# A change to a kernel

A Trainium2 kernel in raw Bass. Each change is traced through the code before it is run; then its result is given, and at the end why.

## The inputs

From the reference program:

~~~python
kernel_name = 'mk_adaln_d2_jaxref_r8_d7e0b1'
~~~

The reference program's inputs, by name, type and shape:

~~~text
L0_attn_x: float32 [1, 2048, 128]
L0_attn_W_q: float32 [128, 128]
L0_attn_W_dkv: float32 [128, 32]
L0_attn_W_uk: float32 [32, 128]
L0_attn_W_uv: float32 [32, 128]
L0_attn_W_o: float32 [128, 128]
L0_attn_ln_gamma: float32 [32]
L0_attn_ln_beta: float32 [32]
L0_ffn_Wr: float32 [8, 128]
L0_ffn_W1: float32 [8, 128, 512]
L0_ffn_W2: float32 [8, 512, 128]
L0_c: float32 [1, 128]
L0_wmod: float32 [128, 768]
L1_attn_Wq: float32 [16, 8, 8]
L1_attn_Wk: float32 [16, 8, 8]
L1_attn_Wv: float32 [16, 8, 8]
L1_attn_Wo: float32 [128, 128]
L1_ffn_gate_w: float32 [8, 128]
L1_ffn_expert_gate: float32 [8, 352, 128]
L1_ffn_expert_up: float32 [8, 352, 128]
L1_ffn_expert_down: float32 [8, 128, 352]
L1_ffn_shared_gate: float32 [352, 128]
L1_ffn_shared_up: float32 [352, 128]
L1_ffn_shared_down: float32 [128, 352]
L1_c: float32 [1, 128]
L1_wmod: float32 [128, 768]
~~~

## The kernel

This version passes the check below. Parts that the changes do not touch are left out, as marked.

~~~python
import numpy as np
import concourse.bass as bass
from concourse import mybir
from concourse.alu_op_type import AluOpType as ALU
from contextlib import ExitStack
from itertools import accumulate
from collections import namedtuple
F32 = mybir.dt.float32
BF = mybir.dt.bfloat16
U32 = mybir.dt.uint32
I32 = mybir.dt.int32
ACT = mybir.ActivationFunctionType
AX = mybir.AxisListType
P = 128
T = 2048
D = 128
H, HD = 16, 8
TILES = T // P
CH = 512
NC4 = T // CH
TPC = CH // P
# ... lines 22 to 24 left out
EPS = 1e-5
NEG = -1e30
SCALE = float(1 / np.sqrt(np.float32(HD)))
GH = 4
NG = H // GH
SHIFT0 = 96
MXBUF = 3
# ... lines 32 to 35 left out
C_ID, C_MN, C_MT, C_UP, C_BD, C_I8, C_IT, C_TH, C_IL, C_TK, C_TR, C_W = 0, 128, 256, 384, 512, 640, 648, 688, 704, 832, 864, 904
ROW = D + 2
# ... lines 38 to 64 left out
    at = [i for i, m in enumerate(tiles) if paired(m)]
# ... lines 66 to 78 left out
def schedule():
    base = max_order()
# ... lines 81 to 86 left out
    free = [0.0] * MXBUF
# ... lines 88 to 94 left out
    while k < len(base) or s < NST or norms:
        b = len(rot) % MXBUF
        if norms and norms[0][0] <= pe or (k == len(base) and s == NST):
            _, kind, x = norms.pop(0)
# ... lines 99 to 113 left out
        if k < len(base):
            kind, x = base[k]
# ... lines 116 to 169 left out
ORDER, ROT, _ = schedule()
# ... lines 171 to 179 left out
class Count:
    def __init__(self, sem):
        self.sem, self.value = sem, 0
# ... lines 183 to 185 left out
def open_first(nc, m, dram):
    with ExitStack() as ctx:
        sb = lambda n, s, d=F32: ctx.enter_context(nc.sbuf_tensor(n, s, d))
        free_q, free_k = (t[1][:].bitcast(F32).rearrange("p j t -> p (j t)") for t in (m.QS, m.KS))
        xn, hT = free_q[:, 0:T].rearrange("p (b d) -> p b d", d=D), free_q[:, T:2 * T]
# ... lines 191 to 198 left out
        ln = LayerNorm(nc, ctx, m, 0, xn)
        parts, bank = m.parts, m.bank
# ... lines 201 to 223 left out
        with nc.Block() as block:
# ... lines 225 to 253 left out
            def _(pe):
                def turn(c):
                    if c >= 2:
                        pe.wait_ge(ht_ready, c - 1)
                    ln.wait_chunk(pe, c)
                    for t4 in range(TPC):
                        mm = pe.transpose(bank[1 + c % 2][:, t4 * P:(t4 + 1) * P], xn[:, c * TPC + t4], m.consts[:, C_ID:C_ID + P])
                    mm.then_inc(turned, 1)
# ... lines 262 to 304 left out
                pe.wait_ge(ht_ready, NC4)
# ... lines 306 to 326 left out
            def _(act):
                def turned_out(c):
                    if c == 0:
                        act.wait_ge(modc_ready.sem, 5)
                    act.wait_ge(turned, c + 1)
                    act.activation(hT[:, cols(c)], bank[1 + c % 2], ACT.Identity, bias=m.modc[:, 0:1], scale=m.modc[:, 1:2]).then_inc(ht_ready, 1)
# ... lines 333 to 344 left out
                def v_rows(c):
                    act.wait_ge(v_ready, c + 1)
                    act.copy(m.vall[:, c * TPC:(c + 1) * TPC], bank[VBANK[c]].rearrange("p (b d) -> p b d", d=D)).then_inc(v_out, 1)
                act.wait_ge(mod_loaded, 16)
# ... lines 349 to 362 stand in the diff
                act.activation(root[:], a[:], ACT.Sqrt).then_inc(lat_root, 1)
                hi(0)
                for c in range(NC4):
                    act.wait_ge(latT_turned, c + 1)
                    act.activation(latT[:, cols(c)], bank[1 + c % 2][0:LAT], ACT.Identity, bias=m.lngb[:, 1:2],
                                   scale=m.lngb[:, 0:1]).then_inc(latT_ready, 1)
# ... lines 369 to 380 left out
            def _(v):
                def rope(n):
# ... lines 383 to 386 left out
                    v.tensor_tensor(tmp[n % 2][:, 0], product(n), cosT[:, cols(c)], ALU.mult).then_inc(cos_done, 1)
                    v.tensor_tensor(tmp[n % 2][:, 1], rotated(n), sinT[:, cols(c)], ALU.mult).then_inc(proj_used, 1)
                    if n % 2 == 0:
                        add_turned(v, n)
                def residue(n):
# ... lines 392 to 395 left out
                    v.tensor_tensor(res[n % 2][:], qf[n % 2][:], parts[i][:, 0, cols(c)], ALU.subtract).then_inc(r_done, 1)
                def chunk_in(c):
                    v.wait_ge(x_loaded[c], 16)
# ... lines 399 to 405 stand in the diff
                v.wait_ge(cols_ready, 1)
                v.tensor_copy(m.modc[:], bank[0][:, 0:8]).then_inc(modc_ready.sem, 1)
                v.wait_ge(modc_ready.sem, modc_ready.next())
                for i in (1, 3, 5, 7):
                    v.tensor_scalar(m.modc[:, i:i + 1], m.modc[:, i:i + 1], 1.0, None, ALU.add).then_inc(modc_ready.sem, 1)
                chunk_in(2)
                invert(1)
                chunk_in(3)
                invert(2)
                invert(3)
                v.wait_ge(pack_loaded, 32)
                for src, dst in ((m.wq, m.wqr), (m.wuk, m.wukr)):
                    v.tensor_scalar(dst[:, 0:P // 2], src[:, P // 2:P], -1., None, ALU.mult).then_inc(weights_ready, 1)
                    v.tensor_copy(dst[:, P // 2:P], src[:, 0:P // 2]).then_inc(weights_ready, 1)
                v.tensor_copy(m.identb[:], m.consts[:, C_ID:C_ID + P]).then_inc(weights_ready, 1)
# ... lines 421 to 423 left out
                for i in range(3):
                    v.tensor_tensor(m.w1bd[:, i].rearrange("p (h e) -> p h e" if i == 2 else "p (e h) -> p h e", e=HD),
                                    m.consts[:, C_BD:C_BD + P].rearrange("p (h e) -> p h e", e=HD),
                                    m.w1small[:, i:i + 1, :].to_broadcast([P, H, HD]), ALU.mult).then_inc(weights_ready, 1)
# ... lines 428 to 432 left out
                v.tensor_reduce(mean[:], lat, AX.X, ALU.add).then_inc(chain.sem, 1)
                v.wait_ge(chain.sem, chain.next())
                v.tensor_scalar(mean[:], mean[:], 1 / LAT, None, ALU.mult).then_inc(chain.sem, 1)
                v.wait_ge(chain.sem, chain.next())
                v.tensor_tensor(cen, lat, mean[:].unsqueeze(2).to_broadcast([P, TILES, LAT]), ALU.subtract).then_inc(chain.sem, 1)
                v.wait_ge(chain.sem, chain.next())
                v.tensor_tensor(sq, cen, cen, ALU.mult).then_inc(chain.sem, 1)
                v.wait_ge(chain.sem, chain.next())
                v.tensor_reduce(a[:], sq, AX.X, ALU.add).then_inc(chain.sem, 1)
                v.wait_ge(chain.sem, chain.next())
                v.tensor_scalar(a[:], a[:], 1 / LAT, EPS, ALU.mult, ALU.add).then_inc(lat_var, 1)
# ... lines 444 to 447 left out
                v.tensor_tensor(latn[:], cen, y[:].unsqueeze(2).to_broadcast([P, TILES, LAT]), ALU.mult).then_inc(latn_ready, 1)
# ... lines 449 to 454 left out
                v.tensor_scalar(s2, g2, 0., 2., ALU.is_ge, ALU.mult).then_inc(gates.sem, 1)
                v.wait_ge(gates.sem, gates.next())
                v.tensor_scalar(s2, s2, -1., None, ALU.add).then_inc(gates.sem, 1)
                v.wait_ge(gates.sem, gates.next())
                v.tensor_tensor(g2, g2, s2, ALU.mult).then_inc(gates.sem, 1)
# ... lines 460 to 462 left out
                v.tensor_tensor(g2, g2, s2, ALU.mult).then_inc(gates.sem, 1)
                v.wait_ge(gates.sem, gates.next())
                for l in range(2):
                    v.tensor_tensor(m.wo[l], m.wo[l], m.gates[:, 2 * l], ALU.mult).then_inc(weights_ready, 1)
            @block.gpsimd
            def _(g):
                for z, rows in enumerate((m.KS[0], m.QS[0])):
                    g.memset(rows[64:P].bitcast(F32), 0.).then_inc(pool_set, 1)
# ... lines 471 to 475 left out
                for n in range(NS + 1):
                    if n < NS and n % 2:
                        add_turned(g, n)
                    if n:
                        i, c = steps[n - 1]
                        g.wait_ge(mid_done, n)
                        g.tensor_tensor(parts[i][:, 2, cols(c)], res[(n - 1) % 2][:], parts[i][:, 1, cols(c)], ALU.subtract).then_inc(lo_done, 1)
def reciprocal_root(v, act_done, count, a, root, y, t):
    v.wait_ge(act_done[0], act_done[1])
    v.reciprocal(y, root).then_inc(count.sem, 1)
    v.wait_ge(count.sem, count.next())
    v.tensor_tensor(t, y, y, ALU.mult).then_inc(count.sem, 1)
    v.wait_ge(count.sem, count.next())
    v.tensor_tensor(t, t, a, ALU.mult).then_inc(count.sem, 1)
    v.wait_ge(count.sem, count.next())
    v.tensor_scalar(t, t, -.5, 1.5, ALU.mult, ALU.add).then_inc(count.sem, 1)
# ... lines 492 to 540 stand in the diff
        hT, xn, got = sb("hT", [P, T]), sb("xn", [P, TILES, D]), m.back
        res = [sb(f"res{i}", [P, CH]) for i in range(2)]
        ln = LayerNorm(nc, ctx, m, 2, xn)
        parts, bank = m.parts, m.bank
        steps = [(i, c) for c in range(NC4) for i in range(2)]
# ... lines 546 to 556 stand in the diff
                        sp.wait_ge(lo_done, 2 * c + i + 1)
                        store(sp, m, 1, dram, i, cols(c), m.sem(f"stored{c}"))
                    if c == 0:
                        sp.wait_ge(m.sem("stored0"), 16 * 3)
                        load_q(sp, m, 1, dram, 0, cols(0), m.sem("first_in0"))
                        load_k(sp, m, 1, dram, 0, cols(0), m.sem("first_in0"))
                for i in range(2):
                    sp.wait_ge(lo_done, NS - 1 + i)
                    store(sp, m, 1, dram, i, slice(T // 2, T), m.sem("stored2"))
            @block.tensor
            def _(pe):
                def turn(c):
                    ln.wait_chunk(pe, c)
                    if c >= 2:
                        pe.wait_ge(ht_ready, c - 1)
                    for t4 in range(TPC):
                        mm = pe.transpose(bank[c % 2][:, t4 * P:(t4 + 1) * P], xn[:, c * TPC + t4], m.consts[:, C_ID:C_ID + P])
                    mm.then_inc(turned, 1)
                def heads(c):
                    pe.wait_ge(ht_ready, c + 1)
                    for i in range(2):
# ... lines 578 to 580 left out
                        pe.matmul(product(n), m.w1bd[:, i], hT[:, cols(c)], start=True, stop=True).then_inc(proj_ready, 1)
                def values(c):
                    if c >= 2:
                        pe.wait_ge(v_out, c - 1)
                    for t4 in range(TPC):
                        b = c * TPC + t4
                        mm = pe.matmul(bank[2 + c % 2][:, t4 * P:(t4 + 1) * P], hT[:, b * P:(b + 1) * P], m.w1bd[:, 2], start=True, stop=True)
                    mm.then_inc(v_ready, 1)
                turn(0)
                for c in range(NC4):
                    heads(c)
                    if c + 1 < NC4:
                        turn(c + 1)
                    values(c)
            @block.scalar
            def _(act):
                def turned_out(c):
                    act.wait_ge(turned, c + 1)
                    act.activation(hT[:, cols(c)], bank[c % 2], ACT.Identity, bias=m.modc[:, 4:5], scale=m.modc[:, 5:6]).then_inc(ht_ready, 1)
# ... lines 600 to 605 left out
                    act.wait_ge(r_done, n + 1)
                    act.copy(parts[i][:, 1, cols(c)], res[n % 2][:]).then_inc(mid_done, 1)
                def v_rows(c):
# ... lines 609 to 618 stand in the diff
                    hi(2 * c)
                    hi(2 * c + 1)
                    if c + 1 < NC4:
# ... lines 622 to 628 stand in the diff
            def _(v):
                def residue(n):
                    i, c = steps[n]
# ... lines 632 to 634 left out
                    v.tensor_tensor(res[n % 2][:], product(n), parts[i][:, 0, cols(c)], ALU.subtract).then_inc(r_done, 1)
                def chunk_in(c):
                    add_rows(v, m, 0, c, got)
# ... lines 638 to 644 stand in the diff
                invert(1)
                for c in range(NC4):
                    if c + 2 < NC4:
                        chunk_in(c + 2)
                    residue(2 * c)
                    if c + 2 < NC4:
                        invert(c + 2)
# ... lines 652 to 657 stand in the diff
Q_LOADS, K_LOADS = 9, 3
LOADS = 1 + 3 + 3 + 1
def store(sp, m, L, dram, i, cols, done):
    dst = bass.AP(dram[f"{('q_parts', 'k_parts')[i]}{L}"].tensor, cols.start, [[T, P], [P * T, 3], [1, cols.stop - cols.start]])
    sp.dma_start(dst, m.parts[i][:, :, cols]).then_inc(done, 16)
def clear_shift(eng, m, dram, p, done):
    eng.dma_start(m.QS[p][SHIFT0:SHIFT0 + 2 * GH], bass.AP(dram["zrow"].tensor, 0, [[T, 2 * GH], [0, GH], [1, T]])).then_inc(done, 16)
KD_AT = 3 * T
def load_q(eng, m, L, dram, g, cols, done):
    for a in range(3):
        for b in range(3):
            r = (3 * a + b) * HD
            eng.dma_start(m.QS[g % 2][r:r + HD, :, cols], bass.AP(
                dram[f"q_parts{L}"].tensor, (a * P + g * GH) * T + cols.start,
                [[H * T, HD], [T, GH], [1, cols.stop - cols.start]])).then_inc(done, 16)
def load_k(eng, m, L, dram, g, cols, done):
    for a in range(3):
        r = 3 * a * HD
        eng.dma_start(m.KS[g % 2][r:r + 3 * HD, :, cols], bass.AP(
# ... lines 677 to 681 left out
def load_group(eng, m, L, dram, g, done, before, under_way=2):
# ... lines 683 to 685 left out
    for a in range(3):
        rows = slice(3 * a * HD, 3 * (a + 1) * HD)
# ... lines 688 to 692 left out
    for n, (dst, src) in enumerate(moves):
        if n >= under_way:
            z = n - under_way
            eng.wait_ge(done[z % 2], 16 * (before * LOADS // 2 + z // 2 + 1))
        eng.dma_start(dst, src).then_inc(done[n % 2], 16)
# ... lines 698 to 701 left out
def add_rows(v, m, L, c, got):
    added = m.sem("cb_added")
    v.wait_ge(m.sem(f"rows_back{c}"), 16 * (L + 1))
    for i in range(2):
        xs = m.x[:, c * TPC:(c + 1) * TPC]
        v.tensor_tensor(xs, xs, got[:, c * TPC:(c + 1) * TPC, i], ALU.add).then_inc(added, 1)
        v.wait_ge(added, 2 * (L * NC4 + c) + i + 1)
def attention(nc, m, L, dram, weight_loads, ln):
    with ExitStack() as ctx:
        sb = lambda name, s, d=F32: ctx.enter_context(nc.sbuf_tensor(f"{name}_at{L}", s, d))
        QS, KS = m.QS, m.KS
# ... lines 713 to 721 left out
        st, mxb, avb = m.st, m.mxb, m.avb
# ... lines 723 to 745 left out
        with nc.Block() as block:
# ... lines 747 to 815 left out
            def _(pe):
# ... lines 817 to 822 left out
                def rotate(k):
                    kind, x = ROT[k]
# ... lines 825 to 911 left out
            def _(act):
# ... lines 913 to 918 left out
                if L:
                    load_q(act, m, L, dram, 0, slice(T // 2, T), first_in[2])
                load_k(act, m, L, dram, 0, slice(T // 2, T), first_in[2])
                def rectify(k):
                    n = DIFF_OF[ROT[k][1]]
                    if n >= RELUS:
                        act.wait_ge(mx_free, freed(ROT_OF[ROT[DIFFS[n - RELUS]][1]]))
# ... lines 926 to 929 left out
                for item in ORDER:
                    if item[0] == "rot" and ROT[item[1]][0] == "diff":
                        rectify(item[1])
                    elif item[0] == "scores":
# ... lines 934 to 938 left out
                        act.activation(probs[:, s % 2, 2 * half:2 * half + 2, off:CH], st[half][:, :, off:CH], ACT.Exp,
                                       scale=SCALE).then_inc(exp_done[half], 1)
# ... lines 941 to 946 stand in the diff
                    v.sem_inc(mx_free, MXBUF)
                for k, (kind, x) in enumerate(ROT):
                    if kind == "diff":
# ... lines 950 to 952 left out
                    if kind == "max":
                        g, Q, j, qb, c = x
                        u, w = UNITS.index((g, Q)), max_width(x)
                        dst = mxp[:, u % 4, qb * GH + j, c:c + 1]
                        if paired(x):
                            n = DIFF_OF[x]
                            v.wait_ge(diff_done, L * ND + n + 1)
                            ins = v.tensor_tensor_reduce(relu[:, n % RELUS], buf[:], relu[:, n % RELUS], 1.0, -3e38, ALU.add, ALU.max, dst)
                        elif c < Q:
                            ins = v.tensor_reduce(dst, buf[:, 0:w], AX.X, ALU.max)
                        else:
                            ins = v.tensor_tensor_reduce(junk[:, k % MXBUF, 0:w], buf[:, 0:w], m.maskN[:, CH - w:], 1.0, -3e38,
                                                         ALU.add, ALU.max, dst)
                        ins.then_inc(mx_free, 1)
                        if (j, qb, c) == (GH - 1, TPC - 1, Q):
# ... lines 968 to 973 left out
                            v.tensor_tensor(ns[:, :, 1], mx[:, u % 4, :], ns[:, :, 0], ALU.subtract).then_inc(shift_split, 1)
                    elif kind == "turn":
                        if x >= 4:
                            v.wait_ge(shift_set[x % 4], 16 * (L * (NU // 4) + x // 4))
                        v.tensor_copy(shrow[:, x % 4, :], buf[:].bitcast(BF)[0:2 * GH, 0:CH]).then_inc(shift_row, 1)
                        v.wait_ge(shift_row, UB + x + 1)
# ... lines 980 to 985 stand in the diff
                        v.wait_ge(mx_free, freed(k))
                        ln.stats(v, x)
                    else:
# ... lines 989 to 992 left out
                        v.tensor_tensor(att[:, TPC * Q:TPC * Q + TPC, GH * g:GH * g + GH], sums[:, :, :, 0:HD],
                                        rec[:, x % 2].unsqueeze(3).to_broadcast([P, TPC, GH, HD]), ALU.mult).then_inc(mx_free, 1)
def route(nc, m, L, dram, ln, experts, shared=None):
    with ExitStack() as ctx:
        sb = lambda name, s, d=F32: ctx.enter_context(nc.sbuf_tensor(f"{name}_rt{L}", s, d))
        hT = m.hT
        S3 = [P, TILES, E8]
        val, eq, cand, sel2, both = (sb(k, S3) for k in "val eq cand sel2 both".split())
        m1, m2, ix, sm, dif, ex = (sb(k, [P, TILES]) for k in "m1 m2 ix sm dif ex".split())
        ohs, ranked = (m.back[:, 12 + 2 * i:14 + 2 * i].rearrange("p b i d -> p (b i d)")[:, 0:2 * TILES * E8].rearrange(
            "p (i b e) -> p i b e", i=2, e=E8) for i in range(2))
        oh1, oh2 = ohs[:, 0], ohs[:, 1]
        slot, place = sb("slot", [P, 2 * TILES]), sb("place", [P, 3, 2 * TILES], U32)
        hi, lo = sb("hi", [P, 2 * TILES]), sb("lo", [P, 2 * TILES])
        free = m.back[:].rearrange("p b i d -> p (b i d)")
        n32 = TILES * SLOTS
        is_hi, told = (free[:, i * n32:(i + 1) * n32].bitcast(F16).rearrange("p (t s) -> p t s", s=SLOTS) for i in range(2))
        is_lo = m.vall[:].rearrange("p b d -> p (b d)").bitcast(F16).rearrange("p (t s) -> p t s", s=P)
        found, filled, empty, row = sb("found", [P, 2, SLOTS]), sb("filled", [P, SLOTS]), sb("empty", [P, SLOTS]), sb("row", [P, SLOTS])
        tot, run = sb("tot", [P, E8, TILES]), sb("run", [P, E8, TILES])
        rank = sb("rank", S3)
# ... lines 1014 to 1020 stand in the diff
        both_ready, exp_in, exp_out, token_ready = (m.sem("rt_" + n) for n in "both exp_in exp_out token".split())
        k = m.rt_chain
        s4 = L * NC4
        C = m.consts
        iota = C[:, C_I8:C_I8 + E8].unsqueeze(1).to_broadcast(S3)
        bc = lambda a: a.unsqueeze(2).to_broadcast(S3)
        f2 = lambda a: a.rearrange("p b e -> p (b e)")
        later = experts(ctx)
        with nc.Block() as block:
# ... lines 1030 to 1052 stand in the diff
                if shared:
                    shared.first_products(pe)
                pe.wait_ge(both_ready, 2 * L + 2)
                pe.matmul(m.bank[5][:, 0:P], C[:, C_UP:C_UP + P], f2(both[:]), start=True, stop=True)
# ... lines 1057 to 1060 left out
                for t in range(2 * TILES):
                    if t % 8 == 0:
                        pe.wait_ge(lo_ready, L * 4 + t // 8 + 1)
                    i = t // TILES
                    mm = pe.matmul(m.bank[4][:, 2 * P + i * SLOTS:2 * P + (i + 1) * SLOTS], is_lo[:, t], told[:, t],
                                   start=t % TILES == 0, stop=t % TILES == TILES - 1, skip_group_check=True)
                mm.then_inc(found_ready, 1)
                if shared:
                    shared.last_products(pe)
# ... lines 1070 to 1080 stand in the diff
                else:
                    act.activation(f2(val[:]), f2(val[:]), ACT.Exp).then_inc(exp_out, 1)
                if shared:
                    shared.on_act(act)
# ... lines 1085 to 1093 stand in the diff
                v.wait_ge(logits_ready, L + 1)
                v.tensor_copy(f2(val[:]), m.bank[4][:, 0:P]).then_inc(k.sem, 1)
                v.wait_ge(k.sem, k.next(3))
                if L == 1:
                    v.tensor_reduce(m1[:], val[:], AX.X, ALU.max).then_inc(k.sem, 1)
                    v.wait_ge(k.sem, k.next())
                    v.tensor_tensor(val[:], val[:], bc(m1[:]), ALU.subtract).then_inc(exp_in, 2 - L)
                    v.wait_ge(exp_out, L + 1)
                    v.tensor_reduce(sm[:], val[:], AX.X, ALU.add).then_inc(k.sem, 1)
# ... lines 1103 to 1105 left out
                    v.tensor_tensor(val[:], val[:], bc(sm[:]), ALU.mult).then_inc(k.sem, 1)
                    v.wait_ge(k.sem, k.next())
                for src, top, oh in ((val, m1, oh1), (sel2, m2, oh2)):
# ... lines 1109 to 1112 left out
                    v.tensor_tensor(cand[:], eq[:], iota, ALU.mult).then_inc(k.sem, 1)
# ... lines 1114 to 1118 left out
                    if src is val:
                        v.scalar_tensor_tensor(f2(sel2[:]), f2(oh1), NEG, f2(val[:]), ALU.mult, ALU.add).then_inc(k.sem, 1)
                        v.wait_ge(k.sem, k.next())
                v.tensor_tensor(both[:], oh1, oh2, ALU.add).then_inc(both_ready, 1)
                if L == 0:
                    v.tensor_tensor(dif[:], m2[:], m1[:], ALU.subtract).then_inc(exp_in, 1)
                    v.wait_ge(exp_out, 1)
                    v.tensor_scalar(sm[:], ex[:], 1., None, ALU.add).then_inc(k.sem, 1)
                    v.wait_ge(k.sem, k.next())
                    v.reciprocal(m.rows[:, :, D], sm[:]).then_inc(k.sem, 1)
                    v.wait_ge(k.sem, k.next())
                    v.tensor_tensor(dif[:], ex[:], m.rows[:, :, D], ALU.mult).then_inc(k.sem, 1)
                    v.wait_ge(k.sem, k.next())
                    v.tensor_tensor(m.rows[:, :, D + 1], dif[:], m.rows[:, :, D], ALU.subtract).then_inc(rows_ready, 1)
                else:
                    v.tensor_tensor(sm[:], m1[:], m2[:], ALU.add).then_inc(k.sem, 1)
                    v.tensor_tensor(dif[:], m2[:], m1[:], ALU.subtract).then_inc(k.sem, 1)
                    v.wait_ge(k.sem, k.next(2))
                    v.tensor_scalar(sm[:], sm[:], 1e-20, None, ALU.add).then_inc(k.sem, 1)
# ... lines 1138 to 1140 left out
                    v.tensor_tensor(m.rows[:, :, D], m1[:], sm[:], ALU.mult).then_inc(k.sem, 1)
                    v.wait_ge(k.sem, k.next())
                    v.tensor_tensor(m.rows[:, :, D + 1], dif[:], sm[:], ALU.mult).then_inc(rows_ready, 1)
# ... lines 1144 to 1146 left out
                v.tensor_tensor_scan(f2(run[:]), f2(tot[:]), zero8[:], 0., ALU.add, ALU.add).then_inc(k.sem, 1)
                v.wait_ge(k.sem, k.next())
                if L == 1:
                    v.tensor_reduce(npad[:], tot[:], AX.X, ALU.add).then_inc(k.sem, 1)
                    v.wait_ge(k.sem, k.next())
                    v.tensor_tensor(cmp[:], npad[:].unsqueeze(2).to_broadcast([P, E8, TILES]),
                                    C[:, C_TH:C_TH + TILES].unsqueeze(1).to_broadcast([P, E8, TILES]), ALU.is_gt).then_inc(k.sem, 1)
                    v.wait_ge(k.sem, k.next())
                    v.tensor_reduce(endt[:], cmp[:], AX.X, ALU.add).then_inc(k.sem, 1)
                    v.wait_ge(k.sem, k.next())
                    v.tensor_tensor_scan(texp[:, 0:E8], endt[:], zero8[:, 0:E8], 0., ALU.add, ALU.add).then_inc(k.sem, 1)
                    v.wait_ge(k.sem, k.next())
                    v.tensor_tensor(npad[:], texp[:, 0:E8], endt[:], ALU.subtract).then_inc(k.sem, 1)
# ... lines 1160 to 1162 left out
                    v.tensor_scalar(npad[:], npad[:], float(P), None, ALU.mult).then_inc(k.sem, 1)
                    v.tensor_reduce(texp[:], grid[:], AX.X, ALU.add).then_inc(k.sem, 1)
                    v.wait_ge(k.sem, k.next(2))
                    v.tensor_scalar(m.tile_expert[:], texp[:], float(E8 - 1), None, ALU.min).then_inc(k.sem, 1)
                    v.tensor_tensor(endt[:], run[:, :, 0], tot[:, :, 0], ALU.subtract).then_inc(k.sem, 1)
                    v.wait_ge(k.sem, k.next(2))
                    v.tensor_tensor(npad[:], npad[:], endt[:], ALU.subtract).then_inc(k.sem, 1)
                    v.wait_ge(k.sem, k.next())
                    v.tensor_tensor(run[:], run[:], npad[:].unsqueeze(2).to_broadcast([P, E8, TILES]), ALU.add).then_inc(k.sem, 1)
# ... lines 1172 to 1225 left out
def take(g, m, L, dram, n):
    e, t4 = (n % 4, 0) if L else (n // TPC, n % TPC)
# ... lines 1228 to 1232 left out
class SharedExpert:
    ON_POOL = 9
    def __init__(self, m, gw, uw, dw):
        self.m, self.gw, self.uw, self.dw = m, gw, uw, dw
        free = [q[:].bitcast(F32).rearrange("p j t -> p (j t)") for q in m.QS]
        self.hid = [free[0][:, 3 * i * CH:3 * (i + 1) * CH].rearrange("p (f t) -> p f t", f=3) for i in range(2)]
        self.sg = [free[0][:, (6 + i) * CH:(7 + i) * CH] for i in range(2)]
        self.up = [free[1][:, i * CH:(i + 1) * CH] for i in range(2)]
        (self.gu_ready, self.silu_done, self.up_out, self.pool_hid, self.dve_hid, self.down_ready, self.x_done, self.folded) = (
            m.sem("sh_" + n) for n in "gu silu up_out pool_hid dve_hid down x folded".split())
# ... lines 1243 to 1248 left out
        m, S = self.m, E8
# ... lines 1250 to 1259 left out
        m, S = self.m, E8
# ... lines 1261 to 1265 left out
        for t4 in range(TPC):
# ... lines 1267 to 1307 left out
    def add(self, v, c):
# ... lines 1309 to 1329 left out
def experts0(nc, m, dram, ctx, w1, w2):
    sb = lambda name, s, d=F32: ctx.enter_context(nc.sbuf_tensor(f"{name}_f0", s, d))
    rows, weight = m.got, [sb(f"weight{i}", [P, TPC]) for i in range(2)]
    hT = [m.weights[:, 2 * E8 * FF0 + i * CH:2 * E8 * FF0 + (i + 1) * CH] for i in range(2)]
    hid = [m.back[:, 8 * i:8 * (i + 1)].rearrange("p b i d -> p (b i d)").rearrange("p (f c) -> p f c", c=CH) for i in range(2)]
    eo = [m.vall[:, 4 * i:4 * i + 4] for i in range(4)] + [m.hT[:].rearrange("p (b d) -> p b d", d=D)[:, 4 * i:4 * i + 4] for i in range(4)]
    taken, weighted, stored = [m.sem(f"f0_taken{i}") for i in range(E8)], m.sem("f0_weighted"), m.sem("f0_stored")
    turned, ht_ready, up_ready, hid_ready, down_ready, eo_ready = (m.sem("f0_" + n) for n in "turned ht up hid down eo".split())
    FB = FF0 // P
    bank = m.bank
# ... lines 1340 to 1354 left out
    def on_tensor(pe):
        def turn(e):
            pe.wait_ge(taken[e], 16 * TPC)
            for t4 in range(TPC):
                mm = pe.transpose(bank[e % 2][:, t4 * P:(t4 + 1) * P], rows[e][:, t4, 0:D], m.consts[:, C_ID:C_ID + P])
            mm.then_inc(turned, 1)
# ... lines 1361 to 1411 left out
def experts1(nc, m, dram, ctx, gw, uw, dw):
    sb = lambda name, s, d=F32: ctx.enter_context(nc.sbuf_tensor(f"{name}_f1", s, d))
    rows, weight = [r[:, 0] for r in m.got], [sb(f"weight{i}", [P, 1]) for i in range(4)]
    weighted = m.sem("f1_weighted")
    free, at = m.QS[1][:].bitcast(F32).rearrange("p j t -> p (j t)"), 2 * CH
# ... lines 1417 to 1420 left out
    hT = [part(P) for i in range(2)]
# ... lines 1422 to 1425 left out
    taken, stored = [m.sem(f"f1_taken{i}") for i in range(4)], [m.sem(f"f1_stored{i}") for i in range(4)]
    (turned, ht_ready, gu_ready, silu_done, hid_ready, hid_turned, hidT_ready, down_ready, eo_ready) = (
        m.sem("f1_" + n) for n in "turned ht gu silu hid hid_turned hidT down eo".split())
# ... lines 1429 to 1447 left out
    def on_tensor(pe):
        expert = lambda n: pe.value_load(m.tile_expert[0:1, bass.ds(n, 1)], min_val=0, max_val=E8 - 1)
        def turn(z, q):
            pe.wait_ge(taken[z], 16 * (q + 1))
            pe.transpose(X[z % 2][:, 0:P], rows[z][:, 0:D], ident).then_inc(turned, 1)
# ... lines 1453 to 1563 left out
class Memory:
    def __init__(self, nc, ctx):
        sb = lambda n, s, d=F32: ctx.enter_context(nc.sbuf_tensor(n, s, d))
        self.sems = {}
        self.new_sem = lambda n: ctx.enter_context(nc.semaphore(n))
        self.x, self.vall = sb("x", [P, TILES, D]), sb("vall", [P, TILES, D])
        self.QS = [sb(f"qs{p}", [P, GH, T], BF) for p in range(2)]
        self.KS = [sb(f"ks{p}", [P, GH, T], BF) for p in range(2)]
        self.VS = [sb(f"vs{p}", [P, TILES, GH, 32]) for p in range(2)]
        self.weights = sb("weights", [P, max(2 * E8 * FF0, (E8 + 1) * (2 * FF1 + 3 * D))])
        self.parts = [self.weights[:, 3 * i * T // 2:3 * (i + 1) * T // 2].bitcast(BF).rearrange("p (a t) -> p a t", a=3) for i in range(2)]
        self.pack, self.lpack = sb("pack_sb", [P, W_PACK]), sb("lpack_sb", [LAT, 2 * D + 2])
        at = {}
        o = 0
        for name, w in PACK:
            at[name], o = self.pack[:, o:o + w], o + w
        self.consts, self.wq, self.wdkv = at["consts"], at["wq0"], at["wdkv"]
        self.wo, self.wr = [at["wo0"], at["wo1"]], [at["wr0"], at["wr1"]]
        self.w1small = at["w1small"].rearrange("p (i e) -> p i e", e=HD)
        self.wuk, self.wuv, self.lngb = self.lpack[:, 0:D], self.lpack[:, D:2 * D], self.lpack[:, 2 * D:2 * D + 2]
        self.identb, self.maskTb, self.maskN = sb("identb", [P, P], BF), sb("maskTb", [P, P], BF), sb("maskN", [P, CH])
        self.wqr, self.wukr, self.w1bd = sb("wqr", [P, D]), sb("wukr", [LAT, D]), sb("w1bd", [P, 3, D])
        self.modc, self.gates = sb("modc", [P, 8]), sb("gates", [P, 4, D])
        self.iota = sb("iota", [P, P], F16)
        self.token, self.dest, self.second = sb("token", [P, SLOTS], U32), sb("dest", [P, SLOTS], U32), sb("second", [P, SLOTS])
        self.tile_expert = sb("tile_expert", [P, 40], I32)
        self.st = [ctx.enter_context(nc.psum_tensor(f"st{i}", [P, 2, CH], F32)) for i in range(2)]
        self.mxb = [ctx.enter_context(nc.psum_tensor(f"mx{i}", [P, CH], F32)) for i in range(MXBUF)]
        self.avb = ctx.enter_context(nc.psum_tensor("av", [P, CH], F32))
        self.bank = [self.st[0][:, 0], self.st[0][:, 1], self.st[1][:, 0], self.st[1][:, 1]] + [b[:] for b in self.mxb] + [self.avb[:]]
        self.ln_chain, self.pj_chain, self.rt_chain = (Count(self.sem(n)) for n in ("ln_chain", "pj_chain", "rt_chain"))
        self.kd_chain = Count(self.sem("kd_chain"))
        self.weights_total = 0
    def sem(self, name):
        if name not in self.sems:
            self.sems[name] = self.new_sem(name)
        return self.sems[name]
def adaln_two_layers(nc, *aps):
    dram = dict(zip(INPUTS, aps))
    out = aps[-1]
    for L in range(2):
# ... lines 1605 to 1607 left out
        dram[f"table{L}"] = nc.dram_tensor(f"table{L}", [T, ROW], F32).ap()
        dram[f"eo{L}"] = nc.dram_tensor(f"eo{L}", [2 * T + (0, ROWS1)[L], D], F32).ap()
    with ExitStack() as ctx:
        m = Memory(nc, ctx)
        open_first(nc, m, dram)
        for L in range(2):
            if L:
                open_second(nc, m, dram)
                lctx.close()
            lctx = ctx.enter_context(ExitStack())
            with ExitStack() as wctx:
                if L == 0:
                    w1 = m.weights[:, 0:E8 * FF0].rearrange("p (e f) -> p e f", f=FF0)
                    w2 = m.weights[:, E8 * FF0:2 * E8 * FF0].rearrange("p (k d) -> p k d", d=D)
                    weight_loads = [(w1[:, e], dram["w1"][e]) for e in range(E8)] + [
                        (w2[:, 4 * e:4 * e + 4], dram["w2"][e].rearrange("(k p) d -> p k d", p=P)) for e in range(E8)]
                else:
                    n1 = (E8 + 1) * FF1
                    gw, uw = (m.weights[:, i * n1:(i + 1) * n1].rearrange("p (e f) -> p e f", f=FF1) for i in range(2))
                    dw = m.weights[:, 2 * n1:2 * n1 + (E8 + 1) * 3 * D].rearrange("p (e k d) -> p e k d", k=3, d=D)
# ... lines 1628 to 1638 stand in the diff
                else:
                    route(nc, m, L, dram, ln, lambda at: experts1(nc, m, dram, at, gw, uw, dw), SharedExpert(m, gw, uw, dw))
        combine(nc, m, dram, out)
INPUTS = ["x", "mod", "pack", "lpack", "cos", "sin", "zo", "zrow", "w1", "w2", "gw", "uw", "dw"]
def layout(i):
# ... lines 1644 to 1646 left out
    consts[:, C_ID:C_ID + P] = np.eye(P)
# ... lines 1648 to 1653 left out
    consts[:, C_TH:C_TH + TILES] = P * np.arange(TILES)
    consts[:, C_IL:C_IL + P] = np.arange(P)
    consts[:, C_TK:C_TK + 2 * TILES] = np.tile(P * np.arange(TILES), 2)[None, :] + q[:, None] + 1
# ... lines 1657 to 1666 left out
    both = lambda e, s: np.concatenate([a[e], a[s][None]]).transpose(2, 0, 1)
# ... lines 1668 to 1694 left out
~~~

## The check

Each version is built for the chip and then run in the instruction-level simulator with its race detector on. The run must end, and the outputs must be finite and agree with the reference within bounds. A version can fail by a data race, a semaphore race, a deadlock, NaN or inf, wrong values, a read of memory that it has not written, or a refusal by the build. The simulator fills memory that was never written with NaN and refuses most reads of bytes that still belong to an earlier tile. The race detector takes semaphore waits and drains, with what follows from them, as order. Queue order serves between TensorE's matmuls and transposes, except in the row-tile case below; on another engine it does not order a compute instruction's write after an earlier compute instruction's read, whatever the distance. It also counts as data races, when nothing orders them, two engines on one PSUM bank and 32-partition quadrant, reads included; two matmuls from different row tiles of one tiling mode into one bank and quadrant; and two Pool instructions in which different Q7 cores both read or both write the same 16 partitions, the cores being counted from each operand's start partition. A wait on an engine's compute instruction covers its earlier compute instructions. Most reads of SBUF or PSUM bytes last written under another tensor's name are refused, padding included.

## Change 1, to the kernel above

~~~diff
--- before.py
+++ after.py
@@ -349,14 +349,14 @@
                 act.activation(scol[:], mod[:, 0:2], ACT.Silu).then_inc(silu_done, 1)
                 ln.take_root(act, 0)
                 ln.take_root(act, 1)
-                ln.normalise_on_act(act, 0)
+                ln.normalise_on_act(act, 0, 1)
                 ln.take_root(act, 2)
-                ln.normalise_on_act(act, 1)
+                ln.normalise_on_act(act, 1, 2)
                 turned_out(0)
                 ln.take_root(act, 3)
-                ln.normalise_on_act(act, 2)
+                ln.normalise_on_act(act, 2, 3)
                 turned_out(1)
-                ln.normalise_on_act(act, 3)
+                ln.normalise_on_act(act, 3, 4)
                 turned_out(2)
                 turned_out(3)
                 act.wait_ge(lat_var, 1)
@@ -399,7 +399,6 @@
                     ln.stats(v, c)
                 def invert(c):
                     ln.invert(v, c)
-                    ln.set_shift(v, c)
                 chunk_in(0)
                 chunk_in(1)
                 invert(0)
@@ -492,49 +491,47 @@
     v.wait_ge(count.sem, count.next())
     v.tensor_tensor(y, y, t, ALU.mult).then_inc(count.sem, 1)
     v.wait_ge(count.sem, count.next())
+FINISHED = tuple(x for kind, x in ROT if kind == "out")
+EARLY = NC4 - 1
 class LayerNorm:
-    def __init__(self, nc, ctx, m, n, xn):
-        self.xn, self.taken = xn, 0
-        self.roots = (0, NC4, NC4 + 1, 2 * NC4 + 1)[n]
+    def __init__(self, nc, ctx, m, n, xn, order=tuple(range(NC4))):
+        self.xn, self.taken, self.order = xn, 0, order
+        self.roots = (0, NC4, NC4 + 2, 2 * NC4 + 2)[n]
         sb = lambda name, s: ctx.enter_context(nc.sbuf_tensor(f"{name}_ln{n}", s, F32))
         self.m, self.base = m, n * NC4
         self.st, self.mv = sb("st", [P, TILES, 6]), sb("mv", [P, TILES, 2])
         self.a, self.root, self.y, self.t, self.shift = (sb(k, [P, TILES]) for k in "a root y t shift".split())
         self.chain, self.var_ready, self.root_done, self.xn_ready = m.ln_chain, m.sem("ln_var"), m.sem("ln_root"), m.sem("ln_xn")
-        self.shift_ready, self.shifts = m.sem("ln_shift"), n // 2 * NC4
+        self.shift_ready, self.shifts = m.sem("ln_shift"), self.roots
     def stats(self, v, c):
         m, k = self.m, self.chain
-        for b in range(c * TPC, (c + 1) * TPC):
-            v.bn_stats(self.st[:, b], m.x[:, b]).then_inc(k.sem, 1)
+        z = self.order.index(c) * TPC
+        for t4 in range(TPC):
+            v.bn_stats(self.st[:, z + t4], m.x[:, c * TPC + t4]).then_inc(k.sem, 1)
         v.wait_ge(k.sem, k.next(TPC))
-        for b in range(c * TPC, (c + 1) * TPC):
-            v.bn_aggr(self.mv[:, b], self.st[:, b]).then_inc(k.sem, 1)
+        for t4 in range(TPC):
+            v.bn_aggr(self.mv[:, z + t4], self.st[:, z + t4]).then_inc(k.sem, 1)
         v.wait_ge(k.sem, k.next(TPC))
-        v.tensor_scalar(self.a[:, c * TPC:(c + 1) * TPC], self.mv[:, c * TPC:(c + 1) * TPC, 1], EPS, None, ALU.add).then_inc(self.var_ready, 1)
+        v.tensor_scalar(self.a[:, z:z + TPC], self.mv[:, z:z + TPC, 1], EPS, None, ALU.add).then_inc(self.var_ready, 1)
         self.taken += 1
         v.wait_ge(self.var_ready, self.base + self.taken)
-    def take_root(self, act, c=None):
-        n, cs = (NC4, slice(0, TILES)) if c is None else (c + 1, slice(c * TPC, (c + 1) * TPC))
-        act.wait_ge(self.var_ready, self.base + n)
+    def take_root(self, act, first, count=1):
+        cs = slice(first * TPC, (first + count) * TPC)
+        act.wait_ge(self.var_ready, self.base + first + count)
         act.activation(self.root[:, cs], self.a[:, cs], ACT.Sqrt).then_inc(self.root_done, 1)
-    def invert(self, v, c=None):
-        cs = slice(0, TILES) if c is None else slice(c * TPC, (c + 1) * TPC)
+    def invert(self, v, first, count=1):
+        cs = slice(first * TPC, (first + count) * TPC)
         self.roots += 1
         reciprocal_root(v, (self.root_done, self.roots), self.chain, self.a[:, cs], self.root[:, cs], self.y[:, cs], self.t[:, cs])
-    def set_shift(self, v, c):
-        cs = slice(c * TPC, (c + 1) * TPC)
         v.scalar_tensor_tensor(self.shift[:, cs], self.mv[:, cs, 0], -1., self.y[:, cs], ALU.mult, ALU.mult).then_inc(self.shift_ready, 1)
-    def normalise_on_act(self, act, c):
-        act.wait_ge(self.shift_ready, self.shifts + c + 1)
-        for b in range(c * TPC, (c + 1) * TPC):
-            act.activation(self.xn[:, b], self.m.x[:, b], ACT.Identity, bias=self.shift[:, b:b + 1],
-                           scale=self.y[:, b:b + 1]).then_inc(self.xn_ready, 1)
-    def normalise(self, v, c):
-        m = self.m
-        for b in range(c * TPC, (c + 1) * TPC):
-            v.tensor_scalar(self.xn[:, b], m.x[:, b], self.mv[:, b, 0:1], self.y[:, b:b + 1], ALU.subtract, ALU.mult).then_inc(self.xn_ready, 1)
-    def wait_chunk(self, pe, c):
-        pe.wait_ge(self.xn_ready, TPC * (self.base + c + 1))
+    def normalise_on_act(self, act, place, inverts):
+        act.wait_ge(self.shift_ready, self.shifts + inverts)
+        for t4 in range(TPC):
+            z, b = place * TPC + t4, self.order[place] * TPC + t4
+            act.activation(self.xn[:, b], self.m.x[:, b], ACT.Identity, bias=self.shift[:, z:z + 1],
+                           scale=self.y[:, z:z + 1]).then_inc(self.xn_ready, 1)
+    def wait_chunk(self, eng, c):
+        eng.wait_ge(self.xn_ready, TPC * (self.base + self.order.index(c) + 1))
 def open_second(nc, m, dram):
     with ExitStack() as ctx:
         sb = lambda name, s, d=F32: ctx.enter_context(nc.sbuf_tensor(f"{name}_pj1", s, d))
@@ -546,11 +543,13 @@
         NS = len(steps)
         names = "turned ht_ready v_ready v_out proj_ready hi_done r_done mid_done lo_done".split()
         turned, ht_ready, v_ready, v_out, proj_ready, hi_done, r_done, mid_done, lo_done = (m.sem("pj1_" + k) for k in names)
+        rows_zero = m.sem("pj1_rows_zero")
         product = lambda n: bank[4 + n % 4]
         cols = lambda c: slice(c * CH, (c + 1) * CH)
         with nc.Block() as block:
             @block.sync
             def _(sp):
+                sp.wait_ge(rows_zero, 1)
                 clear_shift(sp, m, dram, 0, m.sem("first_in0"))
                 for c in range(2):
                     for i in range(2):
@@ -609,10 +608,10 @@
                     act.wait_ge(v_ready, c + 1)
                     act.copy(m.vall[:, c * TPC:(c + 1) * TPC], bank[2 + c % 2].rearrange("p (b d) -> p b d", d=D)).then_inc(v_out, 1)
                 ln.take_root(act, 0)
-                ln.normalise_on_act(act, 0)
+                ln.normalise_on_act(act, 0, 1)
                 ln.take_root(act, 1)
                 turned_out(0)
-                ln.normalise_on_act(act, 1)
+                ln.normalise_on_act(act, 1, 2)
                 for c in range(NC4):
                     if c + 2 < NC4:
                         ln.take_root(act, c + 2)
@@ -622,7 +621,7 @@
                         turned_out(c + 1)
                     mid(2 * c)
                     if c + 2 < NC4:
-                        ln.normalise_on_act(act, c + 2)
+                        ln.normalise_on_act(act, c + 2, c + 2 + 1)
                     mid(2 * c + 1)
                     v_rows(c)
             @block.vector
@@ -638,7 +637,6 @@
                     ln.stats(v, c)
                 def invert(c):
                     ln.invert(v, c)
-                    ln.set_shift(v, c)
                 chunk_in(0)
                 invert(0)
                 chunk_in(1)
@@ -652,6 +650,8 @@
                     residue(2 * c + 1)
             @block.gpsimd
             def _(g):
+                g.memset(m.QS[0][64:P].bitcast(F32), 0.).then_inc(rows_zero, 1)
+                g.wait_ge(rows_zero, 1)
                 for n, (i, c) in enumerate(steps):
                     g.wait_ge(mid_done, n + 1)
                     g.tensor_tensor(parts[i][:, 2, cols(c)], res[n % 2][:], parts[i][:, 1, cols(c)], ALU.subtract).then_inc(lo_done, 1)
@@ -941,6 +941,9 @@
                         if half == 1 and STEPS[s][2] == 0 and s:
                             evacuate(UNIT[s] - 1)
                 evacuate(NU - 1)
+                ln.take_root(act, 0, EARLY)
+                for z in range(EARLY):
+                    ln.normalise_on_act(act, z, 1)
             @block.vector
             def _(v):
                 if L == 0:
@@ -980,6 +983,8 @@
                         v.sem_inc(mx_free, 1)
                     elif kind == "attT":
                         v.tensor_copy(attT[:], buf[:]).then_inc(mx_free, 1)
+                        if x == ln.order[EARLY]:
+                            ln.invert(v, 0, EARLY)
                     elif kind == "out":
                         xs = m.x[:, x * TPC:(x + 1) * TPC].rearrange("p b d -> p (b d)")
                         v.tensor_tensor(xs, xs, buf[:], ALU.add).then_inc(mx_free, 1)
@@ -1014,7 +1019,6 @@
         npad, cmp, endt, texp = sb("npad", [P, E8]), sb("cmp", [P, E8, TILES]), sb("endt", [P, E8]), sb("texp", [P, 40])
         zero8, ones = sb("zero8", [P, P]), sb("ones", [P, P])
         xn = m.rows[:, :, 0:D]
-        ln.xn = xn
         rows_ready, split_ready, told_ready, lo_ready, found_ready = (m.sem("rt_" + n) for n in "rows split told lo found".split())
         grid = sb("grid", [P, 40, E8])
         turned, ht_ready, logits_ready, counted = (m.sem("rt_" + n) for n in "turned ht logits counted".split())
@@ -1030,23 +1034,24 @@
             @block.sync
             def _(sp):
                 sp.wait_ge(rows_ready, L + 1)
-                for c in range(NC4):
+                for c in ln.order:
                     ln.wait_chunk(sp, c)
                     sp.dma_start(dram[f"table{L}"].rearrange("(b p) d -> p b d", p=P)[:, c * TPC:(c + 1) * TPC],
                                  m.rows[:, c * TPC:(c + 1) * TPC]).then_inc(m.sem("rt_stored"), 16)
                 later.on_sync(sp)
             @block.tensor
             def _(pe):
-                def turn(c):
+                def turn(z):
+                    c = ln.order[z]
                     ln.wait_chunk(pe, c)
                     for t4 in range(TPC):
-                        mm = pe.transpose(m.bank[c][:, t4 * P:(t4 + 1) * P], xn[:, c * TPC + t4], C[:, C_ID:C_ID + P])
+                        mm = pe.transpose(m.bank[z][:, t4 * P:(t4 + 1) * P], xn[:, c * TPC + t4], C[:, C_ID:C_ID + P])
                     mm.then_inc(turned, 1)
                 turn(0)
-                for c in range(NC4):
-                    if c + 1 < NC4:
-                        turn(c + 1)
-                    pe.wait_ge(ht_ready, s4 + c + 1)
+                for z, c in enumerate(ln.order):
+                    if z + 1 < NC4:
+                        turn(z + 1)
+                    pe.wait_ge(ht_ready, s4 + z + 1)
                     for b in range(c * TPC, (c + 1) * TPC):
                         mm = pe.matmul(m.bank[4][:, b * E8:(b + 1) * E8], hT[:, b * P:(b + 1) * P], m.wr[L], start=True, stop=True)
                 mm.then_inc(logits_ready, 1)
@@ -1070,11 +1075,13 @@
                 later.on_tensor(pe)
             @block.scalar
             def _(act):
-                ln.take_root(act)
-                for c in range(NC4):
-                    act.wait_ge(turned, s4 + c + 1)
-                    act.activation(hT[:, c * CH:(c + 1) * CH], m.bank[c][:], ACT.Identity, bias=m.modc[:, 4 * L + 2:4 * L + 3],
+                ln.take_root(act, EARLY)
+                for z, c in enumerate(ln.order):
+                    act.wait_ge(turned, s4 + z + 1)
+                    act.activation(hT[:, c * CH:(c + 1) * CH], m.bank[z][:], ACT.Identity, bias=m.modc[:, 4 * L + 2:4 * L + 3],
                                    scale=m.modc[:, 4 * L + 3:4 * L + 4]).then_inc(ht_ready, 1)
+                    if z == 0:
+                        ln.normalise_on_act(act, EARLY, 2)
                 act.wait_ge(exp_in, L + 1)
                 if L == 0:
                     act.activation(ex[:], dif[:], ACT.Exp).then_inc(exp_out, 1)
@@ -1085,9 +1092,7 @@
                 later.on_act(act)
             @block.vector
             def _(v):
-                ln.invert(v)
-                for c in range(NC4):
-                    ln.normalise(v, c)
+                ln.invert(v, EARLY)
                 v.memset(ones[:], 1.).then_inc(both_ready, 1)
                 v.memset(zero8[:], 0.).then_inc(k.sem, 1)
                 v.tensor_copy(m.iota[:], C[:, C_IL:C_IL + P]).then_inc(k.sem, 1)
@@ -1628,11 +1633,12 @@
                     weight_loads = [(dst[:, 3 * z:3 * z + 3], dram[key][:, 3 * z:3 * z + 3])
                                     for z in range(3) for dst, key in ((gw, "gw"), (uw, "uw"), (dw, "dw"))]
                 m.weights_total += len(weight_loads)
-                ln = LayerNorm(nc, lctx, m, 2 * L + 1, None)
+                free = (m.QS, m.KS)[L][0][:].bitcast(F32).rearrange("p j t -> p (j t)")
+                m.rows = free[:, 0:TILES * ROW].rearrange("p (b d) -> p b d", d=ROW)
+                ln = LayerNorm(nc, lctx, m, 2 * L + 1, m.rows[:, :, 0:D], FINISHED)
                 attention(nc, m, L, dram, weight_loads, ln)
                 m.back = lctx.enter_context(nc.sbuf_tensor(f"back{L}", [P, TILES, 2, D], F32))
                 m.hT = wctx.enter_context(nc.sbuf_tensor(f"hT{L}", [P, T], F32))
-                m.rows = wctx.enter_context(nc.sbuf_tensor(f"rows{L}", [P, TILES, ROW], F32))
                 m.got = [wctx.enter_context(nc.sbuf_tensor(f"taken{L}_{z}", [P, TPC, ROW], F32)) for z in range((E8, 4)[L])]
                 if L == 0:
                     route(nc, m, L, dram, ln, lambda at: experts0(nc, m, dram, at, w1, w2))
~~~

### Trace

1. Hunks in order.
 - open_first act: `normalise_on_act` gains an invert count. DVE: `set_shift` leaves `invert`.
 - LayerNorm: `order`, places `z`, new `ln_root`/`ln_shift` bases, ranged `take_root` and `invert`. The DVE `normalise` is gone.
 - open_second: new semaphore `rows_zero`, a Pool memset of `QS[0][64:P]`, an sp wait, and the same LayerNorm edits.
 - attention: act tail roots and normalises three places. DVE inverts three places at the `attT` of `ln.order[EARLY]`.
 - route: sp, PE and act walk `ln.order`. Bank index becomes place `z`. The last place is normalised on act.
 - driver: `m.rows` becomes a view of `QS[0]` (L=0) or `KS[0]` (L=1).

2. Semaphore totals. `ln_root`: n=0 takes four roots, n=1 takes `take_root(0, EARLY)` and `take_root(act, EARLY)`, two; n=2 four; n=3 two. The bases are then 0, 4, 6, 10, which is `(0, NC4, NC4 + 2, 2 * NC4 + 2)`. Each `invert` makes one `shift_ready` increment, so the same bases hold, and `self.shifts` is copied from `self.roots` before any increment. `ln_xn`: four places of four tiles per n, 16, all on act. For n=1 `wait_chunk` at place 0 waits 4*(4+0+1)=20, at place 3 waits 32. `ln_var`: four per n; n=1 waits 7 early and 8 late. All agree.

3. open_first and open_second order. `invert(0..3)` runs in order, and `normalise_on_act(act, 3, 4)` waits 4 at n=0. In open_second the loop gives c=0: place 2, inverts 3; c=1: place 3, inverts 4. With `shifts`=6 the waits are 9 and 10. The default order makes place equal chunk. Fine.

4. Does DVE read `y` safely for the shift? `reciprocal_root` ends with `v.tensor_tensor(y, y, t, ALU.mult).then_inc(count.sem, 1)` and a wait. Then `scalar_tensor_tensor` reads `mv[:, cs, 0]` and `y[:, cs]`, both [P, 12] for the early call. `mv` was waited through `k.next(TPC)`. The act wait on `shift_ready` covers `y` and `m.x` as earlier DVE instructions. Closed.

5. Can the early invert deadlock? Act does `evacuate(NU - 1)`, then waits `ln_var` ≥ base+3. DVE at `attT` of `order[3]` waits `ln_root`. It must have run stats of `order[0..2]` already; these sit in the three earlier `out` entries of ROT. `order[3]` is the last `out`, and `attT[:]` is written whole by each turn, a single buffer, so the pairs `attT`, `out` would be expected in sequence. The schedule lines that build the pairs are left out. Act must also reach its tail: the last chunk's transposed attention needs its last unit's norm, and every other chunk's norm precedes its own `out`. No norm or max should then remain on DVE, so act's ORDER items are not held. After the invert DVE does the final `out`, whose matmul needs only the `attT` copy already signalled through `mx_free`. No cycle is printed.

6. Does act overwrite live `QS[0]` at L=0? `free[:, 0:TILES * ROW]` is 16*130=2080 of 4096 fp32. Groups use `QS[g % 2]`; groups 0 and 2 use slot 0 and group 3 slot 1. Act reaches the tail after exponentiating every score and evacuating the final unit. The waits on PE for those cover earlier PE reads of group 2, maxima included; load and shift DMAs for that group precede the PE reads that waited for them. At L=1 `KS[0]` has the same pattern. The exact unit order is in lines left out, but group 3 is the last group and uses slot 1. No conflicting access appears.

7. Who else uses those bytes in route? At L=1 `SharedExpert` takes all of `QS[0]` through `hid` and `sg` (8*512=4096 fp32) and `QS[1]` for `up`; experts1 takes `QS[1]` from 2*CH. `KS[0]` is named by neither in printed lines. At L=0 experts0 uses weights, back, vall and `m.hT`. The choice `(m.QS, m.KS)[L]` matches this. Views keep the tensor's name.

8. Does layer 1 then read garbage from `QS[0]`? `load_q` fills rows 0..71, `clear_shift` rows 96..103. Rows 72..95 and 104..127 held zeros from open_first and now hold row data. The new memset covers 64..127 in all columns. sp waits `rows_zero` before `clear_shift` and before its `load_q`, which also writes 64..71. Act's later `load_q` stands in the next Block. The memset follows route 0, whose table store was gathered from. `KS[0]` is dirtied only after its last use. The Trainium skill states that GpSimd may not touch PSUM; this target is SBUF, so the memset is legal. Closed.

9. route, PE and act. place 0: `turn(0)` waits 20, already met; then `turn(1)`, then `ht_ready` ≥ s4+1. Act writes hT for `order[0]`, then `normalise_on_act(act, EARLY, 2)`, waiting `ln_shift` base+2, supplied by `ln.invert(v, EARLY)` after act's `take_root`. `turn(3)` waits 32, supplied by that normalise, which needs only `turned` s4+1. No cycle. Banks: PE writes `bank[z+1]` while act reads `bank[z]`, logits in bank 4. The Trainium skill's rule that two engines must not meet in one bank and quadrant is kept.

10. Columns D and D+1 are written by DVE while act writes 0:D of the last chunk: disjoint bytes. sp waits `rows_ready` and then `wait_chunk` for each store. Removing `normalise` from DVE takes no `rt_chain` increment: `k.next(3)` still counts zero8, iota and val.

11. Could `shared.add` on DVE overwrite `m.x` while act normalises? The down products follow the logits, which wait for all four `ht_ready`; the last follows act's normalise. The three early chunks were read before the Block, and their transposes also waited `ln_xn`. Ordered.

12. Space falls: `rows` (16*130*4=8320 bytes per partition) is no longer allocated. The names `ROT` and `ROW` exist before use.

13. Weighing. The riskiest access is act's write of `m.rows` over `QS[0]`/`KS[0]` in the attention tail; it is closed by act having waited for the last scores and `evacuate(NU - 1)`. The `rows_zero` memset closes the reload. The residual doubt is the order of `attT` and `out` in the unprinted schedule. The forecast is a pass.

Verdict before the run: it passes the check (chance of passing: 82 in 100).

### Result

The version passed the check.

## Why change 1 passed

A near version failed with a data race:

~~~text
RaceCondition: Serialization hazard (Pool instruction with Q7 core 0 writing SBUF partitions 64-79 then Pool instruction with Q7 core 4 writing SBUF partitions 64-79): the earlier instruction is Pool instruction #132 and engine Pool is only synchronized with Pool instructions through #131 when the current instruction issues; two Q7 cores both reading, or both writing, the same 16 SBUF partitions at the same time can corrupt data and hang the Pool engine (seen on trn2 hardware). Make the Pool engine wait for the earlier instruction's completion before it issues the current one.
Earlier instruction:
[cut]
~~~

From that version to this one:

~~~diff
--- before.py
+++ after.py
@@ -550,4 +550,5 @@
             @block.sync
             def _(sp):
+                sp.wait_ge(rows_zero, 1)
                 clear_shift(sp, m, dram, 0, m.sem("first_in0"))
                 for c in range(2):
@@ -557,5 +558,4 @@
                     if c == 0:
                         sp.wait_ge(m.sem("stored0"), 16 * 3)
-                        sp.wait_ge(rows_zero, 1)
                         load_q(sp, m, 1, dram, 0, cols(0), m.sem("first_in0"))
                         load_k(sp, m, 1, dram, 0, cols(0), m.sem("first_in0"))
@@ -651,5 +651,6 @@
             @block.gpsimd
             def _(g):
-                g.memset(m.QS[0][SHIFT0 - 32:SHIFT0], 0.).then_inc(rows_zero, 1)
+                g.memset(m.QS[0][64:P].bitcast(F32), 0.).then_inc(rows_zero, 1)
+                g.wait_ge(rows_zero, 1)
                 for n, (i, c) in enumerate(steps):
                     g.wait_ge(mid_done, n + 1)
~~~

`m.rows` now lies over `m.QS[0]` in layer 0, so `open_second` must zero rows that `load_q` (0 to 71) and `clear_shift` (96 to 103) leave dirty. The easiest place to break is the Pool queue there.

`g.memset(m.QS[0][64:P].bitcast(F32), 0.)` starts at partition 64, so core 0 writes 64-79. The next Pool compute instruction, `g.tensor_tensor(parts[i][:, 2, cols(c)], ...)`, covers all 128 partitions, and there core 4 writes 64-79. `g.wait_ge(mid_done, n + 1)` follows a ScalarE instruction and brings no wait on the memset. `g.wait_ge(rows_zero, 1)` on Pool itself gives the order.

The near version has no such wait. Its memset of `[SHIFT0 - 32:SHIFT0]` also starts at 64, and the message names cores 0 and 4 on 64-79; the pair is likely this memset and the first `tensor_tensor`. The deciding rule, two Q7 cores writing the same 16 partitions unordered, comes from the message. The GPSIMD page of the Trainium skill adds that consecutive Pool instructions are no barrier between cores.

The widened memset also covers 96 to 103, so the sync wait moved ahead of `clear_shift`; no run of the wide memset without that move is shown.

On a chip. No chip run of this version is shown, and a pass in the simulator leaves that open.

The trace in hindsight. The pass was forecast, but no step closed the Pool risk. Step 1 lists "a Pool memset" and "an sp wait" and leaves out `g.wait_ge(rows_zero, 1)`; step 8 closes on PSUM legality without the cores of the next Pool instruction.

Step 9, "needs only `turned` s4+1": it also needs `ln_shift` at `self.shifts + 2`, 6 or 12, which the same step names just before as base+2. Step 10, "written by DVE while act writes 0:D of the last chunk": those columns follow `logits_ready`, which needs the last place normalised and transposed, so they come later.

Steps 5, 6 and 11 rest partly on left-out lines: the `attT`/`out` order, the unit order, `shared.add`. The pass settles these doubts for the simulator. The other recounted figures hold, 8320 bytes included.

To carry over. When a change adds a Pool instruction on an operand starting above partition 0, map its Q7 cores from that start, compare with the neighbouring Pool instruction, and look for a wait by Pool on the first one's completion.
